# New distribution of the hidden units over partitions when the gate, up and down weights are loaded

A Trainium2 kernel in raw Bass, reviewed for correctness before it was run.

## The reference

~~~python
import numpy as np
import jax
import jax.numpy as jnp
def _softmax(x, axis=-1):
    return jax.nn.softmax(x, axis=axis)
def _gelu(x):
    return jax.nn.gelu(x, approximate=True)
def _silu(x):
    return jax.nn.silu(x)
def _sigmoid(x):
    return jax.nn.sigmoid(x)
def _layernorm(x, axis=-1, eps=1e-05):
    m = jnp.mean(x, axis=axis, keepdims=True)
    v = jnp.var(x, axis=axis, keepdims=True)
    return (x - m) / jnp.sqrt(v + eps)
def _scatter_add(tgt, idx, src, axis=0):
    return tgt.at[idx].add(src)
def _segment_sum(src, seg, n):
    return jax.ops.segment_sum(src, seg, n)
kernel_name = 'mk_prb_d1_jaxref_r4_40b166'
def setup_inputs(seed: int=0):
    np.random.seed(seed)
    _w = jnp.asarray
    def _L0_attn_setup():
        import jax, jax.numpy as jnp
        import numpy as np
        import math
        FACTOR = 1
        key = jax.random.key(seed)
        x = jax.random.normal(key, (8, 128, 1024), dtype=jnp.float32)
        return {'x': x}
    _L0_attn_in = _L0_attn_setup()
    def _L0_ffn_setup():
        import jax, jax.numpy as jnp
        import numpy as np
        _TRIPLES = [(1, 2, 3), (1, 4, 5), (1, 7, 6), (2, 4, 6), (2, 5, 7), (3, 4, 7), (3, 6, 5)]
        def _oct_struct():
            S = np.zeros((8, 8, 8), np.float32)
            S[0, 0, 0] = 1.0
            for i in range(1, 8):
                S[0, i, i] = 1.0
                S[i, 0, i] = 1.0
                S[i, i, 0] = -1.0
            for a, b, c in _TRIPLES:
                for x, y, z in ((a, b, c), (b, c, a), (c, a, b)):
                    S[x, y, z] = 1.0
                    S[y, x, z] = -1.0
            return jnp.asarray(S)
        S_OCT = _oct_struct()
        N_EMBD = 1024
        HIDDEN = 2732
        def ternary_dequant(W):
            scale = jnp.mean(jnp.abs(W))
            Wq = scale * jnp.clip(jnp.round(W / scale), -1.0, 1.0)
            return W + jax.lax.stop_gradient(Wq - W)
        def oct_ternary_linear(xp, W):
            Wq = ternary_dequant(W)
            M = jnp.einsum('jik,jod->koid', S_OCT, Wq)
            return jnp.einsum('...id,koid->...ko', xp, M)
        key = jax.random.key(seed)
        k1, k2, k3, k4 = jax.random.split(key, 4)
        B, T = (2, 512)
        d8, h8 = (N_EMBD // 8, HIDDEN // 8)
        std_in = 1.0 / np.sqrt(N_EMBD)
        std_h = 1.0 / np.sqrt(HIDDEN)
        return {'x': jax.random.normal(k1, (B, T, N_EMBD), jnp.float32), 'w_gate': jax.random.normal(k2, (8, h8, d8), jnp.float32) * std_in, 'w_up': jax.random.normal(k3, (8, h8, d8), jnp.float32) * std_in, 'w_down': jax.random.normal(k4, (8, d8, h8), jnp.float32) * std_h}
    _L0_ffn_in = _L0_ffn_setup()
    _d = {'L0_attn_x': _L0_attn_in['x'], 'L0_ffn_w_gate': _L0_ffn_in['w_gate'], 'L0_ffn_w_up': _L0_ffn_in['w_up'], 'L0_ffn_w_down': _L0_ffn_in['w_down']}
    _x0 = _d['L0_attn_x']
    _d['L0_attn_x'] = jax.random.normal(jax.random.fold_in(jax.random.key(seed), 1), (1, 2048, 1024), dtype=_x0.dtype)
    del _x0
    return _d
def reference(L0_attn_x, L0_ffn_w_gate, L0_ffn_w_up, L0_ffn_w_down):
    def _L0_attn_ref(x):
        import jax, jax.numpy as jnp
        import numpy as np
        import math
        FACTOR = 1
        B, C, L = x.shape
        xh = x[:, None]
        f = jnp.fft.rfft(xh, axis=-1)
        corr = jnp.fft.irfft(f * jnp.conj(f), n=L, axis=-1)
        top_k = int(FACTOR * math.log(L))
        weights, delay = jax.lax.top_k(corr, top_k)
        tmp_corr = jax.nn.softmax(weights, axis=-1)
        init_index = jnp.arange(L)
        idx = (init_index[None, None, None, None, :] + delay[..., None]) % L
        pattern = jnp.take_along_axis(xh[:, :, :, None, :], idx, axis=-1)
        delays_agg = jnp.sum(pattern * tmp_corr[..., None], axis=-2)
        return delays_agg[:, 0]
    def _L0_ffn_ref(x, w_gate, w_up, w_down):
        import jax, jax.numpy as jnp
        import numpy as np
        _TRIPLES = [(1, 2, 3), (1, 4, 5), (1, 7, 6), (2, 4, 6), (2, 5, 7), (3, 4, 7), (3, 6, 5)]
        def _oct_struct():
            S = np.zeros((8, 8, 8), np.float32)
            S[0, 0, 0] = 1.0
            for i in range(1, 8):
                S[0, i, i] = 1.0
                S[i, 0, i] = 1.0
                S[i, i, 0] = -1.0
            for a, b, c in _TRIPLES:
                for x, y, z in ((a, b, c), (b, c, a), (c, a, b)):
                    S[x, y, z] = 1.0
                    S[y, x, z] = -1.0
            return jnp.asarray(S)
        S_OCT = _oct_struct()
        N_EMBD = 1024
        HIDDEN = 2732
        def ternary_dequant(W):
            scale = jnp.mean(jnp.abs(W))
            Wq = scale * jnp.clip(jnp.round(W / scale), -1.0, 1.0)
            return W + jax.lax.stop_gradient(Wq - W)
        def oct_ternary_linear(xp, W):
            Wq = ternary_dequant(W)
            M = jnp.einsum('jik,jod->koid', S_OCT, Wq)
            return jnp.einsum('...id,koid->...ko', xp, M)
        B, T, D = x.shape
        xp = x.reshape(B, T, 8, D // 8)
        gate = oct_ternary_linear(xp, w_gate).reshape(B, T, -1)
        up = oct_ternary_linear(xp, w_up).reshape(B, T, -1)
        h = jax.nn.silu(gate) * up
        hp = h.reshape(B, T, 8, h.shape[-1] // 8)
        out = oct_ternary_linear(hp, w_down).reshape(B, T, D)
        return out
    x = L0_attn_x
    xn = _layernorm(x, axis=-1)
    x = x + _L0_attn_ref(xn) + _L0_ffn_ref(xn, L0_ffn_w_gate, L0_ffn_w_up, L0_ffn_w_down)
    return x
_drawn_inputs = setup_inputs
def setup_inputs(seed=0):
    import zlib
    import numpy as np
    out = dict(_drawn_inputs(seed))
    spreads = {}
    factors = {}
    for name, (base, spread) in spreads.items():
        noise = np.random.default_rng([zlib.crc32(name.encode()), seed]).standard_normal(out[name].shape)
        drawn = base * np.exp(spread * noise) if base else spread * noise
        out[name] = jnp.asarray(drawn.astype(out[name].dtype))
    for name, factor in factors.items():
        out[name] = (out[name] * factor).astype(out[name].dtype)
    return out
~~~

## The kernel before

This version passed the check below.

Parts that the change does not touch are left out, as marked.

~~~python
def octonion_ffn_attention_kernel(nc, x, w_gate, w_up, w_down, dft, lag, out):
    import concourse.bass as bass
    from concourse import mybir
    from contextlib import ExitStack
    F32, F16, I32 = mybir.dt.float32, mybir.dt.float16, mybir.dt.int32
    ALU, ACT, AX = mybir.AluOpType, mybir.ActivationFunctionType, mybir.AxisListType
    P = 128
    ROWS, D = x.shape
    NJ, HB, DB = w_gate.shape
    NC = 3
    REST = HB - 2 * P
    WIDE = (P, P, REST)
    LEFT = REST + REST % 2
    PAIR = 2 * LEFT
    T = 256
    NT = T // P
    G = ROWS // T
    NTILE = ROWS // P
    N_W = NJ * HB * DB
    EPS = 1e-5
    XS = 512.0
    HS = 2.0 ** -7
    POWER = 1.0 / 4096.0
    MARGIN = 112.0
    LAG_SCALE = 16.0
    NL = lag.shape[2]
    NQ = dft.shape[1]
    TOP = 6
    STEPS = 35
    FEW = 64
    UP_SPECTRAL = (((0, 0, 10), (0, 11, 12), (1, 1, 13), (1, 10, 11), (2, 4, 8), (2, 15, 14), (3, 5, 15), (3, 14, 9)),
                   ((0, 6, 12), (0, 7, 8), (1, 12, 13), (1, 13, 9), (2, 2, 14), (2, 3, 10), (3, 8, 15), (3, 9, 11)))
    UP_TERMS = (((0, 18, 1), (0, 19, 5), (1, 20, 3), (1, 23, 6), (2, 16, 2), (2, 21, 4), (3, 17, 7), (3, 22, 0)),
                ((0, 19, 1), (0, 20, 6), (1, 18, 4), (1, 23, 2), (2, 21, 0), (2, 22, 5), (3, 16, 7), (3, 17, 3)))
    DOWN_SPECTRAL = (((0, 2, 9), (0, 9, 13), (1, 3, 12), (1, 8, 8), (2, 6, 11), (2, 13, 15), (3, 7, 14), (3, 12, 10)),
                     ((0, 0, 15), (0, 11, 8), (1, 1, 9), (1, 10, 14), (2, 4, 13), (2, 15, 10), (3, 5, 11), (3, 14, 12)))
    DOWN_TERMS = (((0, 20, 2), (0, 23, 7), (1, 16, 1), (1, 17, 5), (2, 18, 3), (2, 21, 4), (3, 19, 6), (3, 22, 0)),
                  ((0, 21, 2), (0, 24, 4), (1, 19, 0), (1, 20, 7), (2, 22, 5), (2, 23, 1), (3, 18, 6), (3, 25, 3)))
    UP_EIGHTS = ((16, 0, 1, 1), (17, 1, 3, -1), (20, 4, 2, 1), (22, 6, 2, -1))
    DOWN_EIGHTS = ((16, 0, 4, 1), (20, 4, 2, -1), (22, 6, 2, 1), (24, 0, 2, -1))
    NS, NSD = 24, 26
    DIRECTS = 2
# ... lines 43 to 48 left out
    DIRECT = [[(k // 2, j, 4 * (i % 2) + i // 2, -sign if k == 6 else sign) for (j, i), (k, sign) in product.items() if k % 2 == Y] for Y in range(2)]
# ... lines 50 to 54 left out
    OPEN = len(opening)
    units = [u for u, _ in opening]
    SECOND = ("F' L00' *F' L01' G00 +L00' L11' +L01' L10' +G00 H0' +L11' L01 +L10' G01 H1' U00 +L01 +G01 L10 L00 +U00 L11 "
              "+L10 X0 +L00 G10 +L11 N0 H0 +G10 U01 +N0 +U01 H1 G11 X1 N1 +G11 U10 U11 +N1")
    STEADY = ("+U10' G01 +U11' G00 U01 +G01 L00 +G00 U00 +U01 L01 +L00 L10 +U00 L11 +L01 N0 +L10 G11 X0 +L11 +N0 +G11 H0 H1 "
              "F' G10 *F' X1 N1 +G10 U10 U11 +N1")
    FINAL = ("+U10' L11 +U11' G01 G00 +L11 U01 +G01 L10 +G00 U00 +U01 L01 +L10 N0 +U00 +L01 H1 L00 G11 +N0 +L00 +G11 F' H0 "
# ... lines 62 to 70 left out
    N = len(units)
# ... lines 72 to 90 left out
    LAST = len(h_units) - 1
    LAST_UNIT = h_units[LAST]
    CHUNKS = (0, 2, 1)
# ... lines 94 to 114 left out
    with ctx:
        def sb(name, shape, dt):
            return ctx.enter_context(nc.sbuf_tensor(name, shape, dt))
        def sem(name):
            return ctx.enter_context(nc.semaphore(name))
# ... lines 120 to 149 left out
        hv = sb("hv", [P, NT], F32)
        one_half = sb("one_half", [P, 1], F32)
        rr = sb("rr", [P, NT], F32)
        rs = sb("rs", [P, NTILE], F32)
        nmrs = sb("nmrs", [P, NTILE], F32)
        onep = sb("onep", [P, NTILE], F32)
        mh = sb("mh", [P, NT], F32)
        dmin = sb("dmin", [P, NTILE], F32)
        dots = sb("dots", [P, NTILE], F32)
        hb = sm
        flag = sb("flag", [P, 1], I32)
        raw = hop[:, :, :, :, :].rearrange("p a f l t -> p (a f l t)").bitcast(F32)
        stage = [raw[:, 7168:7168 + NJ * NC * DB], raw[:, 10240:10240 + NJ * NC * DB], raw[:, 13312:13312 + NJ * HB]]
        up_stage = [stage[m].rearrange("p (j c d) -> p j c d", j=NJ, c=NC) for m in range(2)]
        down_stage = stage[2].rearrange("p (j h) -> p j h", j=NJ)
        small = zx[:, :, :].rearrange("p t d -> p (t d)").bitcast(F16)
        wt = [small[:, 1024 * i:1024 * (i + 1)].rearrange("p (j d) -> p j d", j=NJ) for i in range(2)]
        tt = [small[:, 2048 + 1024 * i:3072 + 1024 * i].rearrange("p (k v d) -> p k v d", k=4, v=2) for i in range(2)]
        negated = {(0, 0): wd[:, 0:NJ, 2, :], (1, 0): wd[:, NJ:2 * NJ, 2, :], (0, 1): wd[:, 2 * NJ:3 * NJ, 2, :],
                   (1, 1): junk[:, :].rearrange("p (j d) -> p j d", j=NJ)}
        abs_junk = hop[:, 0, :, :, :].rearrange("p f l t -> p (f l t)")
        slow = raw
        slow_x = slow[:, 0:D]
        slow_out = slow[:, D:2 * D]
        slow_corr = slow[:, 2 * D:3 * D]
        slow_w = slow[:, 3 * D:4 * D]
        slow_xx = slow[:, 4 * D:6 * D]
        slow_acc = slow[:, 6 * D:7 * D]
        slow_junk = slow[:, 7 * D:8 * D]
        slow_mask = slow[:, 8 * D:9 * D]
        slow_top = slow[:, 9 * D:9 * D + 8]
        slow_neg = slow[:, 9 * D + 8:9 * D + 9]
        slow_st = slow[:, 9 * D + 16:9 * D + 32]
        acc = ctx.enter_context(nc.psum_tensor("acc", [P, 4, 2, 512], F32))
        def bank_pair(n, rows=P):
            return acc[0:rows, bank[n], :, :]
        x_in = [sem(f"x_in{t}") for t in range(NT)]; zx_in = [sem(f"zx_in{t}") for t in range(NT)]
        w_in = [sem(f"w_in{m}") for m in range(3)]; gate_rest = sem("gate_rest"); tab_in = sem("tab_in"); out_st = sem("out_st")
        const_done = sem("const_done"); padded = sem("padded"); pchain = sem("pchain"); zeroed = sem("zeroed"); row_zero = sem("row_zero"); table_in = sem("table_in")
        abs_done = [sem(f"abs_done{m}") for m in range(3)]
        total_mm = sem("total_mm"); total_read = sem("total_read"); thr_done = [sem(f"thr_done{m}") for m in range(3)]
        wt_mm = sem("wt_mm"); sign_done = sem("sign_done"); tern_done = sem("tern_done"); pairs_done = sem("pairs_done"); first_pairs = sem("first_pairs"); first_slots = sem("first_slots")
        slots_done = sem("slots_done"); eights_done = sem("eights_done"); scales_done = sem("scales_done")
        x_mm = sem("x_mm"); spec_mm = sem("spec_mm"); term_mm = sem("term_mm"); part_mm = sem("part_mm"); part_out = sem("part_out"); dft_mm = sem("dft_mm"); lag_mm = sem("lag_mm"); flag_mm = sem("flag_mm")
        copied = sem("copied"); l1_done = sem("l1_done"); y_done = sem("y_done")
        xhi_done = sem("xhi_done"); neg_done = sem("neg_done"); xhs_done = sem("xhs_done"); xlo_done = sem("xlo_done"); x_ready = sem("x_ready"); fold_done = sem("fold_done")
        left_silu_done = sem("left_silu_done"); left_done = sem("left_done"); turn_mm = sem("turn_mm"); turn_done = sem("turn_done")
        silu_done = sem("silu_done"); h_done = sem("h_done"); hhi_done = sem("hhi_done"); h_free = sem("h_free")
        hpair_done = sem("hpair_done"); hs_done = sem("hs_done"); hhs_done = sem("hhs_done"); h_ready = sem("h_ready")
        sum_done = sem("sum_done"); mean_done = sem("mean_done"); few_sum = sem("few_sum"); squared = sem("squared"); shift_done = sem("shift_done"); first_mean = sem("first_mean"); var_done = sem("var_done");
        newton = sem("newton"); scaled = sem("scaled"); power_of = sem("power_of"); refined = sem("refined"); half_set = sem("half_set"); ln_done = sem("ln_done"); onep_done = sem("onep_done"); norm_done = sem("norm_done"); dot_done = sem("dot_done"); dot_mult = sem("dot_mult")
        power_done = sem("power_done"); bound_done = sem("bound_done"); z_done = sem("z_done"); tail_mult = sem("tail_mult"); tail_high = sem("tail_high"); tail_odd = sem("tail_odd"); tail_pair = sem("tail_pair"); tail_sum = sem("tail_sum"); tail_ready = sem("tail_ready"); out_done = sem("out_done")
        chain = sem("chain"); flag_sum = sem("flag_sum"); flag_done = sem("flag_done"); dve_tick = sem("dve_tick")
        s_sem = {n: sem("slow_" + n) for n in ("x_in", "ex_in", "dve", "act", "st", "ob")}
        s_lag = sem("slow_lag"); s_add = sem("slow_add")
        x_rows = x.rearrange("(n p) d -> n p d", p=P)
        out_rows = out.rearrange("(n p) d -> n p d", p=P)
# ... lines 207 to 214 left out
        def dot_room(g, t):
            return xop[:, g % 2, 4 + 2 * t:6 + 2 * t, :, :].rearrange("p f l t -> p (f l t)").bitcast(F32)
        def last_operands(t, first, level):
            return xop[:, G % 2, first:first + 4, level, P * t:P * (t + 1)]
        def half_of(g, c, first, level):
            if (g, c) == (G - 1, 1):
                return by_tile(xop[:, G % 2, first:first + 4, level, :])
            a, b = halves[g, c]
            return hop[0:WIDE[c], a:b + 1:b - a, first:first + 4, level, :]
        def by_tile(a):
            return a.rearrange("p i (b t) -> p b i t", t=P)
        def left_h(u):
            slot = h_no[u[1], 2, u[2]] % 4
            return hx[:, slot, :, :].rearrange("p i t -> p (i t)")[:, 4 * LEFT * u[3]:4 * LEFT * (u[3] + 1)].rearrange("p (i e) -> p i e", i=4)
        def left_sums(u, kind):
            return bank_pair(place[u]).rearrange("p b (i t) -> p (b i) t", t=T)[:, :, LEFT * kind:LEFT * (kind + 1)]
        last_h = bank_pair(place[LAST_UNIT]).rearrange("p b (i t) -> p (b i) t", t=T)
        last_quarter = acc[:, bank[place[LAST_UNIT]], 0, 0:T]
        last_sums = bank_pair(place["N", G - 1, 1]).rearrange("p b (i t) -> p (b i) t", t=T)
        @block.sync
        def _(sp):
            def left_rows(m, w):
                sp.dma_start(up_stage[m][0:REST, :, 2, :], w[:, 2 * P:HB, :].rearrange("j p d -> p j d")).then_inc(w_in[m], 16)
            for t in range(NT):
                sp.dma_start(xr[:, t, :], x_rows[t, :, :]).then_inc(x_in[t], 16)
            sp.wait_ge(row_zero, 1)
            left_rows(0, w_gate)
            for j, signal in ((0, w_in[0]), (NJ // 2, gate_rest)):
                sp.dma_start(stage[0].rearrange("p (j e) -> p j e", j=NJ)[:, j:j + NJ // 2, 0:2 * DB],
                             w_gate[j:j + NJ // 2, 0:2 * P, :].rearrange("j (p c) d -> p j (c d)", c=2)).then_inc(signal, 16)
            sp.wait_ge(row_zero, 2)
            left_rows(1, w_up)
            sp.dma_start(stage[1].rearrange("p (j e) -> p j e", j=NJ)[:, :, 0:2 * DB],
                         w_up[:, 0:2 * P, :].rearrange("j (p c) d -> p j (c d)", c=2)).then_inc(w_in[1], 16)
            sp.dma_start(down_stage, w_down.rearrange("j o h -> o j h")).then_inc(w_in[2], 16)
            sp.dma_start(dft_sb[:, :, :], dft).then_inc(tab_in, 16)
            sp.dma_start(lag_sb[:, :, :], lag).then_inc(tab_in, 16)
            def load_x(g):
                sp.wait_ge(x_mm, x_no["X", g - 1, 1] + 1)
                sp.wait_ge(dot_done, NT * g)
                for t in range(NT):
                    sp.dma_start(xr[:, t, :], x_rows[NT * g + t, :, :]).then_inc(x_in[t], 16)
            load_x(1)
            load_x(2)
            sp.wait_ge(slots_done, len(slots_no))
            sp.wait_ge(eights_done, eights_no["T", 2, 2] + 1)
            for t in range(NT):
                sp.dma_start(zx[:, t, :], x_rows[t, :, :]).then_inc(zx_in[t], 16)
            for g in range(G):
                for t in range(NT):
# ... lines 265 to 268 left out
                    if k == NTILE - 1:
                        for i, left in enumerate((D // 2, T)):
                            sp.wait_ge(part_out, i + 1)
                            sp.dma_start(out_rows[k, :, left:D >> i], zx[:, t, left:D >> i]).then_inc(out_st, 16)
                    sp.wait_ge(out_done, k + 1)
                    sp.dma_start(out_rows[k, :, 0:left], zx[:, t, 0:left]).then_inc(out_st, 16)
                    if k == 0:
                        load_x(3)
                    if g < G - 1:
                        sp.wait_ge(out_st, 16 * (k + 1))
                        sp.dma_start(zx[:, t, :], x_rows[k + NT, :, :]).then_inc(zx_in[t], 16)
            sp.wait_ge(out_st, 16 * NTILE + 32)
            sp.nop()
        @block.tensor
        def _(pe):
# ... lines 284 to 398 left out
            def spectrum(u):
                take_banks(u)
                if u[1] == 0:
                    pe.wait_ge(tab_in, 32)
                pe.wait_ge(fold_done, u[1] + 1)
                pe.wait_ge(xhs_done, x_no["X", u[1], 0] + 1)
# ... lines 405 to 410 left out
            def lags(u):
                pe.wait_ge(power_done, f_no[u] + 1)
                for t in range(NT):
                    for m in range(NQ):
                        last = nc.tensor.matmul(acc[:, bank[place[u]], 1, NL * t:NL * (t + 1)], pw[:, m, P * t:P * (t + 1)], lag_sb[:, m, :],
                                                start=t == 0 and m == 0, stop=t == NT - 1 and m == NQ - 1)
                last.then_inc(lag_mm, 1)
            def weights(u, components=range(NJ)):
                _, m, c = u
                if 0 in components:
                    take_banks(u)
                    if c == 0:
                        pe.wait_ge(w_in[m], 32 if m < 2 else 16)
                elif m == 0 and c == 0:
                    pe.wait_ge(gate_rest, 16)
                for j in components:
                    if m < 2:
                        src, rows, cols = up_stage[m][0:WIDE[c], j, c, :], P, WIDE[c]
                    else:
                        src, rows, cols = down_stage[:, j, c:2 * P:2] if c < 2 else down_stage[:, j, 2 * P:HB], WIDE[c], DB
                    last = nc.tensor.transpose(acc[0:rows, bank[place[u]], j // 4, P * (j % 4):P * (j % 4) + cols], src,
                                               ident[0:src.shape[0], 0:src.shape[0]])
                if NJ - 1 in components:
                    last.then_inc(wt_mm, 1)
            def total(m, u):
                pe.wait_ge(abs_done[m], 4 if m == 0 else 1)
                if m == 1:
                    pe.wait_ge(silu_done, 1)
                nc.tensor.matmul(acc[:, bank[place[u]], 0, 0:4], ones[:, :], asum[:, m, :], start=True, stop=True).then_inc(total_mm, 1)
            def down(n, u, which, chunks=CHUNKS, banks=(0, 1), spots=range(4)):
                _, g, t = u
                table = DOWN_SPECTRAL if which == 0 else DOWN_TERMS
                seen = set()
                for c in chunks:
                    if which == 0:
                        later = max(h_no[g, c, 0], h_no[g, c, 1])
                        pe.wait_ge(h_ready, min(later + 1, LAST))
                        if later == LAST:
                            pe.wait_ge(tail_ready, t + 1)
                    for Y in range(2):
                        for i, (s, slot, form) in enumerate(table[Y]):
                            for level in range(2) if s // 2 in banks and s in spots else ():
                                at = T * (s % 2) + P * Y
                                dst = last_quarter[:, at:at + P] if spots == (0,) else acc[:, bank[n], s // 2, at:at + P]
                                last = nc.tensor.matmul(dst, operand(g, c, t, form, level),
# ... lines 456 to 565 left out
        def _(act):
# ... lines 567 to 571 left out
            def row_sum(g, t):
# ... lines 573 to 576 left out
                if g == 2:
                    act.wait_ge(l1_done, 16)
                nc.scalar.activation(dump(g), xr[:, t, :], ACT.Copy, accum_out=sm[:, k:k + 1]).then_inc(sum_done, 1)
                if t == NT - 1:
                    act.wait_ge(sum_done, k)
                    nc.scalar.activation(nm[:, NT * g:NT * g + NT], sm[:, NT * g:NT * g + NT], ACT.Copy, scale=-1.0 / D).then_inc(mean_done, 1)
            def row_var(g, t):
# ... lines 584 to 586 left out
                act.wait_ge(var_done, k)
                nc.scalar.activation(dump(g), xr[:, t, :], ACT.Square, bias=nm[:, k:k + 1], accum_out=vr[:, k:k + 1]).then_inc(var_done, 1)
            def dot_sum(g, t):
                k = NT * g + t
                act.wait_ge(dot_mult, k - 2 * NT + 1)
                act.wait_ge(dot_done, k)
                nc.scalar.activation(dj[:, :], dot_room(g, t), ACT.Copy, accum_out=dots[:, k:k + 1]).then_inc(dot_done, 1)
            def base(v):
                _, g, t = v
# ... lines 596 to 623 left out
                for t in range(NT):
                    k = NT * g + t
                    act.wait_ge(refined, i + 4 + t)
                    nc.scalar.activation(nmrs[:, k:k + 1], nm[:, k:k + 1], ACT.Copy, scale=rs[:, k:k + 1]).then_inc(refined, 1)
                nc.scalar.activation(onep[:, two], rs[:, two], ACT.Copy, bias=1.0).then_inc(ln_done, 1)
            def normalise(g, t):
                k = NT * g + t
                act.wait_ge(ln_done, g + 1)
                nc.scalar.activation(xr[:, t, :], xr[:, t, :], ACT.Identity, bias=nmrs[:, k:k + 1], scale=rs[:, k:k + 1]).then_inc(norm_done, 1)
            def absolute_gate(half):
                act.wait_ge(zeroed, 1)
                if half == 0:
                    act.wait_ge(w_in[0], 32)
                else:
                    act.wait_ge(gate_rest, 16)
                quarter = NJ * NC * DB // 4
                cols = slice((2 * half + 1) * quarter, (2 * half + 2) * quarter)
                nc.scalar.activation(abs_junk[:, cols], stage[0][:, cols], ACT.Abs, accum_out=asum[:, 0, 2 + half:3 + half]).then_inc(abs_done[0], 1)
            def absolute(m):
                act.wait_ge(w_in[m], 32 if m < 2 else 16)
                act.wait_ge(zeroed, 1)
                whole = NJ * NC * DB
                if m == 1:
                    act.wait_ge(abs_done[0], 4)
                    nc.scalar.activation(abs_junk[:, 0:whole], stage[1], ACT.Abs, accum_out=asum[:, 1, 0:1]).then_inc(abs_done[1], 1)
                else:
                    act.wait_ge(abs_done[1], 1)
                    nc.scalar.activation(abs_junk[:, 0:NJ * HB], stage[2], ACT.Abs, accum_out=asum[:, 2, 0:1]).then_inc(abs_done[2], 1)
            def signs(u):
                _, m, c = u
                k, n = t_no[u], place[u]
                rows, cols = (P, WIDE[c]) if m < 2 else (WIDE[c], DB)
                act.wait_ge(wt_mm, k + 1)
                act.wait_ge(thr_done[m], 1)
                if k >= 2:
                    act.wait_ge(tern_done, 2 * k - 2)
                if u == ("T", 2, 2):
                    act.wait_ge(pairs_done, slots_no["T", 2, 0] + 1)
                    act.wait_ge(eights_done, eights_no["T", 2, 0] + 1)
                for b in range(2):
                    nc.scalar.activation(wt[k % 2][0:rows, 4 * b:4 * b + 4, 0:cols],
                                         acc[0:rows, bank[n], b, :].rearrange("p (j d) -> p j d", j=4)[:, :, 0:cols],
                                         ACT.Sign, bias=thr[0:rows, m:m + 1]).then_inc(sign_done, 1)
            def negate(u):
                _, m, c = u
# ... lines 669 to 691 left out
            def odd_two(u):
# ... lines 693 to 703 left out
                else:
                    act.wait_ge(spec_mm, sums_no[u] + 1)
                nc.scalar.activation(pk[:, q % 2, :, 0:wide], pair[:, :, T:T + wide], ACT.Copy, scale=XS if u[0] == "X" else 1.0).then_inc(copied, 1)
            def x_high(u):
                act.wait_ge(x_mm, x_no[u] + 1)
# ... lines 709 to 740 left out
                    nc.scalar.activation(h[:, 0:3, :], gates[:, 0:3, :], ACT.Silu, scale=gsc[:, :])
                    nc.scalar.activation(h[:, 3, :], gates[:, 3, :], ACT.Silu, scale=ngsc[:, :]).then_inc(left_silu_done, 1)
                else:
                    nc.scalar.activation(h, gates, ACT.Silu, scale=gsc[:, :]).then_inc(left_silu_done, 1)
            def turned(u):
                m = h_no[u[1], 2, u[2]]
                act.wait_ge(turn_mm, turn_no[u] + 1)
                nc.scalar.activation(hx[0:LEFT, m % 4, :, :], bank_pair(place[u], LEFT).rearrange("p b (i t) -> p (b i) t", t=T), ACT.Copy).then_inc(turn_done, 1)
            def h_high(g, c, Y):
                m = h_no[g, c, Y]
                h = hx[0:WIDE[c], m % 4, :, :]
                if m == 0:
                    act.wait_ge(abs_done[2], 1)
                if m == LAST:
                    act.wait_ge(tail_pair, 2)
                    h = last_h
                elif c < 2:
                    act.wait_ge(h_done, u_no["U", g, c, Y] + 1)
                else:
                    act.wait_ge(turn_done, turn_no["H", g, Y] + 1)
                for v in free_after[g, c]:
                    act.wait_ge(term_mm, prod_no[v] + 1)
                if (g, c) == (G - 1, 1):
                    act.wait_ge(term_mm, last_read[G - 2] + 1)
                nc.scalar.activation(half_of(g, c, 4 * Y, 0), by_tile(h), ACT.Copy).then_inc(hhi_done, 1)
# ... lines 766 to 774 left out
            for t in range(NT):
                act.wait_ge(few_sum, t + 1)
                if t:
                    act.wait_ge(squared, t)
                nc.scalar.activation(junk[:, :].bitcast(mybir.dt.bfloat16), xr[:, t, :], ACT.Square, bias=nmrs[:, t:t + 1], scale=-float(FEW), accum_out=vr[:, t:t + 1]).then_inc(squared, 1)
            absolute_gate(0)
            normalise(0, 0)
# ... lines 782 to 1023 left out
            with act.If(rows_left > 0):
                act.wait_ge(out_st, 16 * NTILE + 32)
                with act.Fori(0, NTILE) as n:
                    act.dma_start(slow_x[:, :], x[bass.ds(P * n, P), :]).then_inc(s_sem["x_in"], 16)
# ... lines 1028 to 1036 left out
        def _(dve):
            count = [0]
            def link(ins):
                count[0] += 1
                ins.then_inc(chain, 1)
                dve.wait_ge(chain, count[0])
            dve.wait_ge(zeroed, 1)
            def thresholds(m, u):
# ... lines 1045 to 1068 left out
            def ternary(u):
# ... lines 1070 to 1072 left out
                for b in range(2):
                    dve.wait_ge(sign_done, 2 * k + b + 1)
                    nc.vector.scalar_tensor_tensor(val[:, 4 * b:4 * b + 4, :],
                                                   acc[0:rows, bank[n], b, :].rearrange("p (j d) -> p j d", j=4)[:, :, 0:cols],
                                                   thr[0:rows, m:m + 1], wt[k % 2][0:rows, 4 * b:4 * b + 4, 0:cols], ALU.is_gt, ALU.min).then_inc(tern_done, 1)
            def weight_slots(u):
                _, m, c = u
# ... lines 1080 to 1098 left out
            def dot(g, t):
# ... lines 1100 to 1103 left out
                nc.vector.scalar_tensor_tensor(dj[:, :], xr[:, t, 0:D // 2], 1.0, xr[:, t, D // 2:D], ALU.mult, ALU.mult,
                                               accum_out=dots[:, k:k + 1]).then_inc(dot_done, 1)
            def bound():
                dve.wait_ge(bound_done, G)
# ... lines 1108 to 1220 left out
            def x_low(u):
                four = bank_pair(place[u]).rearrange("p b (i t) -> p (b i) t", t=T)
                at = 4 * u[2]
                dve.wait_ge(xhi_done, x_no[u] + 1)
                nc.vector.scalar_tensor_tensor(xop[:, u[1] % 2, at:at + 4, 1, :], four, XS, xop[:, u[1] % 2, at:at + 4, 0, :], ALU.mult, ALU.subtract).then_inc(xlo_done, 1)
            def x_adds(u):
                first_adds(u)
                second_adds(u)
            def x_sums_low(u):
                at = NJ + 4 * u[2]
                dve.wait_ge(xhs_done, x_no[u] + 1)
                nc.vector.tensor_tensor(xop[:, u[1] % 2, at:at + 4, 1, :], bank_pair(place[u]).rearrange("p b (i t) -> p (b i) t", t=T),
                                        xop[:, u[1] % 2, at:at + 4, 0, :], ALU.subtract).then_inc(x_ready, 1)
            def product(u):
                m = h_no[hidden(u)]
# ... lines 1236 to 1257 left out
                    nc.vector.scalar_tensor_tensor(res[:, half:most], pair[:, half:most], osc[:, :], res[:, half:most], ALU.mult, ALU.add)
                    nc.vector.scalar_tensor_tensor(res[:, most:D], pair[:, most:D], nosc[:, :], res[:, most:D], ALU.mult, ALU.add).then_inc(part_out, 1)
                    dve.wait_ge(part_mm, 2)
                    nc.vector.scalar_tensor_tensor(res[:, T:half], pair[:, T:half], osc[:, :], res[:, T:half], ALU.mult, ALU.add).then_inc(part_out, 1)
                    dve.wait_ge(term_mm, prod_no[v] + 1)
                    nc.vector.scalar_tensor_tensor(res[:, 0:T], last_quarter, osc[:, :], res[:, 0:T], ALU.mult, ALU.add).then_inc(out_done, 1)
                else:
                    dve.wait_ge(term_mm, prod_no[v] + 1)
                    nc.vector.scalar_tensor_tensor(res[:, 0:most], pair[:, 0:most], osc[:, :], res[:, 0:most], ALU.mult, ALU.add)
                    nc.vector.scalar_tensor_tensor(res[:, most:D], pair[:, most:D], nosc[:, :], res[:, most:D], ALU.mult, ALU.add).then_inc(out_done, 1)
            def absolute_gate(half):
                if half == 0:
                    dve.wait_ge(w_in[0], 32)
                else:
                    dve.wait_ge(gate_rest, 16)
                quarter = NJ * NC * DB // 4
                cols = slice(2 * half * quarter, (2 * half + 1) * quarter)
                nc.vector.tensor_reduce(asum[:, 0, half:half + 1], stage[0][:, cols], AX.X, ALU.add, apply_absolute_value=True).then_inc(abs_done[0], 1)
            for t in range(NT):
                dve.wait_ge(x_in[t], 16)
                nc.vector.tensor_reduce(nmrs[:, t:t + 1], xr[:, t, 0:FEW], AX.X, ALU.add).then_inc(few_sum, 1)
                last = nc.vector.tensor_reduce(sm[:, t:t + 1], xr[:, t, :], AX.X, ALU.add)
            last.then_inc(sum_done, 1)
            dve.wait_ge(sum_done, 1)
            nc.vector.scalar_tensor_tensor(rr[:, :], sm[:, 0:NT], -float(FEW) / D, nmrs[:, 0:NT], ALU.mult, ALU.add).then_inc(shift_done, 1)
            dve.wait_ge(shift_done, 1)
            nc.vector.scalar_tensor_tensor(r0[:, :], rr[:, :], float(D) / FEW ** 2, rr[:, :], ALU.mult, ALU.mult).then_inc(shift_done, 1)
# ... lines 1285 to 1556 left out
        def _(pool):
            for m in range(2):
                nc.gpsimd.memset(up_stage[m][64:P, :, 2, :], 0.0).then_inc(row_zero, 1)
                pool.wait_ge(row_zero, m + 1)
            nc.gpsimd.memset(ident[:, :], 0.0).then_inc(pchain, 1)
            nc.gpsimd.memset(ones[:, :], 1.0).then_inc(const_done, 1)
            pool.wait_ge(pchain, 1)
            nc.gpsimd.affine_select(out=ident[:, :], in_=ident[:, :], compare_op=ALU.not_equal, fill=1.0, base=0,
                                    pattern=[[-1, P]], channel_multiplier=1).then_inc(const_done, 1)
            nc.gpsimd.memset(mh[:, :], -0.5).then_inc(pchain, 1)
            pool.wait_ge(pchain, 2)
            nc.gpsimd.memset(one_half[:, :], 0.5).then_inc(half_set, 1)
            nc.gpsimd.memset(asum[:, :, :], 0.0).then_inc(zeroed, 1)
            if LEFT > REST:
                nc.gpsimd.memset(wl[:, :, :, REST:LEFT], 0.0).then_inc(padded, 1)
            def rstd(g):
                two = slice(NT * g, NT * g + NT)
                pool.wait_ge(var_done, NT * g + NT)
                if g:
                    pool.wait_ge(ln_done, g)
                nc.gpsimd.tensor_scalar(vr[:, two], vr[:, two], 1.0 / D, EPS, ALU.mult, ALU.add).then_inc(newton, 1)
                pool.wait_ge(newton, 6 * g + 1)
                nc.gpsimd.tensor_tensor(r0[:, :], vr[:, two], mh[:, :], ALU.pow).then_inc(newton, 1)
                pool.wait_ge(newton, 6 * g + 2)
                nc.gpsimd.tensor_tensor(rr[:, :], r0[:, :], r0[:, :], ALU.mult).then_inc(newton, 1)
                pool.wait_ge(newton, 6 * g + 3)
                nc.gpsimd.tensor_tensor(rr[:, :], rr[:, :], vr[:, two], ALU.mult).then_inc(newton, 1)
                pool.wait_ge(newton, 6 * g + 4)
                nc.gpsimd.tensor_scalar(rr[:, :], rr[:, :], -0.5, 1.5, ALU.mult, ALU.add).then_inc(newton, 1)
                pool.wait_ge(newton, 6 * g + 5)
                nc.gpsimd.tensor_tensor(rs[:, two], r0[:, :], rr[:, :], ALU.mult).then_inc(newton, 1)
                pool.wait_ge(newton, 6 * g + 6)
                if g == 0:
                    pool.wait_ge(first_mean, 1)
                nc.gpsimd.tensor_tensor(nmrs[:, two], nm[:, two], rs[:, two], ALU.mult).then_inc(ln_done, 1)
                nc.gpsimd.tensor_scalar_add(onep[:, two], rs[:, two], 1.0).then_inc(onep_done, 1)
            rstd(0)
            first = wg[:, 0, :, 0:WIDE[0]]
            two = first[:, 2 * NJ:3 * NJ, :].rearrange("p (b i v) d -> p b i v d", b=2, i=2)
            s = tt[1][:, :, :, 0:WIDE[0]]
            pool.wait_ge(tern_done, 2)
            nc.gpsimd.tensor_tensor(s[:, 0:3:2, :, :], two[:, :, 0, :, :], two[:, :, 1, :, :], ALU.add)
            nc.gpsimd.tensor_tensor(s[:, 1:4:2, :, :], two[:, :, 0, :, :], two[:, :, 1, :, :], ALU.subtract).then_inc(first_pairs, 1)
            pool.wait_ge(first_pairs, 1)
            for op, (a, alu) in enumerate(((0, ALU.add), (0, ALU.subtract), (1, ALU.add), (1, ALU.subtract))):
                last = nc.gpsimd.tensor_tensor(first[:, 4 * op:4 * op + 4, :].rearrange("p (b v) d -> p b v d", b=2),
                                               s[:, a:a + 1, :, :].broadcast_to([P, 2, 2, WIDE[0]]), s[:, 2:4, :, :], alu)
            last.then_inc(first_slots, 1)
            def power(g):
                pool.wait_ge(scaled, 2 * (g - 1))
                nc.gpsimd.tensor_tensor(r0[:, :], vr[:, NT * g:NT * g + NT], mh[:, :], ALU.pow).then_inc(power_of, 1)
            for u in h_units[0:LAST]:
                g, c, Y = hidden(u)
                m = h_no[g, c, Y]
                if m == 0:
                    rstd(1)
                if m in power_before:
                    power(power_before[m])
                if m in dot_at:
                    of = dot_at[m]
                    pool.wait_ge(norm_done, NT * of + NT)
                    pool.wait_ge(term_mm, last_read[of - 2] + 1)
                    for t in range(NT):
                        nc.gpsimd.tensor_tensor(dot_room(of, t), xr[:, t, 0:D // 2], xr[:, t, D // 2:D], ALU.mult).then_inc(dot_mult, 1)
                rows = slice(0, WIDE[c])
                h = hx[rows, m % 4, :, :]
                if u[0] == "U":
                    pool.wait_ge(h_done, u_no[u] + 1)
                else:
                    pool.wait_ge(turn_done, turn_no[u] + 1)
                if m == 0:
                    pool.wait_ge(slots_done, slots_no["T", 0, 1] + 1)
                if m:
                    pool.wait_ge(hs_done, 2 * m)
                nc.gpsimd.tensor_tensor(hs[rows, 4:8:2, :], h[:, 0:4:2, :], h[:, 1:4:2, :], ALU.add)
                nc.gpsimd.tensor_tensor(hs[rows, 5:8:2, :], h[:, 0:4:2, :], h[:, 1:4:2, :], ALU.subtract).then_inc(hpair_done, 1)
                pool.wait_ge(hpair_done, m + 1)
                if m:
                    pool.wait_ge(h_ready, m)
                nc.gpsimd.tensor_tensor(hs[rows, 0:2, :], hs[rows, 4:6, :], hs[rows, 6:8, :], ALU.add).then_inc(hs_done, 1)
                nc.gpsimd.tensor_tensor(hs[rows, 2:4, :], hs[rows, 4:6, :], hs[rows, 6:8, :], ALU.subtract).then_inc(hs_done, 1)
                if m in power_at:
                    power(power_at[m])
                pool.wait_ge(hhi_done, m + 1)
                nc.gpsimd.tensor_tensor(half_of(g, c, 4 * Y, 1), by_tile(h), half_of(g, c, 4 * Y, 0), ALU.subtract).then_inc(h_free, 1)
                pool.wait_ge(hhs_done, m + 1)
                pool.wait_ge(hs_done, 2 * m + 2)
                nc.gpsimd.tensor_tensor(half_of(g, c, NJ + 4 * Y, 1), by_tile(hs[rows, 0:4, :]), half_of(g, c, NJ + 4 * Y, 0), ALU.subtract).then_inc(h_ready, 1)
def kernel(L0_attn_x, L0_ffn_w_gate, L0_ffn_w_up, L0_ffn_w_down):
    import numpy as _np
# ... lines 1647 to 1649 left out
    L, P = 1024, 128
# ... lines 1651 to 1668 left out
    args = [nc.dram_tensor(n, a.shape, _mybir.dt.from_np(a.dtype), kind="ExternalInput").ap() for n, a in arrays.items()]
    out = nc.dram_tensor("out_y", (2048, L), _mybir.dt.float32, kind="ExternalOutput").ap()
# ... lines 1671 to 1674 left out
~~~

## The change

The change reorders the 341 hidden units of each component so that weight rows arrive in longer contiguous runs. Partitions 0 to 79 hold three consecutive units each, partitions 80 to 127 hold two, and the last five units fill the third chunk of partitions 80 to 84. Gate and up rows are loaded straight into that order, and the first gate load no longer waits for the zero fill. The down weights arrive as two column ranges, and GPSIMD spreads the 101 tail columns so that every chunk is a stride-3 slice for the transposes.

~~~diff
--- before.py
+++ after.py
@@ -11,8 +11,12 @@
     REST = HB - 2 * P
     WIDE = (P, P, REST)
     LEFT = REST + REST % 2
     PAIR = 2 * LEFT
+    THIRDS = 80
+    SPLIT = NC * THIRDS
+    ENDS = HB - SPLIT
+    FIVE = REST - THIRDS
     T = 256
     NT = T // P
     G = ROWS // T
     NTILE = ROWS // P
@@ -158,11 +162,12 @@
         dots = sb("dots", [P, NTILE], F32)
         hb = sm
         flag = sb("flag", [P, 1], I32)
         raw = hop[:, :, :, :, :].rearrange("p a f l t -> p (a f l t)").bitcast(F32)
-        stage = [raw[:, 7168:7168 + NJ * NC * DB], raw[:, 10240:10240 + NJ * NC * DB], raw[:, 13312:13312 + NJ * HB]]
+        stage = [raw[:, i:i + NJ * NC * DB] for i in (7168, 10240, 13312)]
         up_stage = [stage[m].rearrange("p (j c d) -> p j c d", j=NJ, c=NC) for m in range(2)]
         down_stage = stage[2].rearrange("p (j h) -> p j h", j=NJ)
+        down_ends = raw[:, 6144:6144 + NJ * ENDS].rearrange("p (j h) -> p j h", j=NJ)
         small = zx[:, :, :].rearrange("p t d -> p (t d)").bitcast(F16)
         wt = [small[:, 1024 * i:1024 * (i + 1)].rearrange("p (j d) -> p j d", j=NJ) for i in range(2)]
         tt = [small[:, 2048 + 1024 * i:3072 + 1024 * i].rearrange("p (k v d) -> p k v d", k=4, v=2) for i in range(2)]
         negated = {(0, 0): wd[:, 0:NJ, 2, :], (1, 0): wd[:, NJ:2 * NJ, 2, :], (0, 1): wd[:, 2 * NJ:3 * NJ, 2, :],
@@ -183,9 +188,9 @@
         acc = ctx.enter_context(nc.psum_tensor("acc", [P, 4, 2, 512], F32))
         def bank_pair(n, rows=P):
             return acc[0:rows, bank[n], :, :]
         x_in = [sem(f"x_in{t}") for t in range(NT)]; zx_in = [sem(f"zx_in{t}") for t in range(NT)]
-        w_in = [sem(f"w_in{m}") for m in range(3)]; gate_rest = sem("gate_rest"); tab_in = sem("tab_in"); out_st = sem("out_st")
+        w_in = [sem(f"w_in{m}") for m in range(3)]; gate_rest = sem("gate_rest"); spread_done = sem("spread_done"); tab_in = sem("tab_in"); out_st = sem("out_st")
         const_done = sem("const_done"); padded = sem("padded"); pchain = sem("pchain"); zeroed = sem("zeroed"); row_zero = sem("row_zero"); table_in = sem("table_in")
         abs_done = [sem(f"abs_done{m}") for m in range(3)]
         total_mm = sem("total_mm"); total_read = sem("total_read"); thr_done = [sem(f"thr_done{m}") for m in range(3)]
         wt_mm = sem("wt_mm"); sign_done = sem("sign_done"); tern_done = sem("tern_done"); pairs_done = sem("pairs_done"); first_pairs = sem("first_pairs"); first_slots = sem("first_slots")
@@ -232,22 +237,29 @@
         last_quarter = acc[:, bank[place[LAST_UNIT]], 0, 0:T]
         last_sums = bank_pair(place["N", G - 1, 1]).rearrange("p b (i t) -> p (b i) t", t=T)
         @block.sync
         def _(sp):
-            def left_rows(m, w):
-                sp.dma_start(up_stage[m][0:REST, :, 2, :], w[:, 2 * P:HB, :].rearrange("j p d -> p j d")).then_inc(w_in[m], 16)
+            def pairs_of_units(m, w, j, signal):
+                sp.dma_start(up_stage[m][THIRDS:P, j, 0:2, :], w[j, SPLIT:SPLIT + 2 * (P - THIRDS), :].rearrange("j (p c) d -> p j c d", c=2)).then_inc(signal, 16)
+            def threes_of_units(m, w, j, signal):
+                sp.dma_start(up_stage[m][0:THIRDS, j, :, :], w[j, 0:SPLIT, :].rearrange("j (p c) d -> p j c d", c=NC)).then_inc(signal, 16)
+            def last_units(m, w):
+                sp.dma_start(up_stage[m][THIRDS:REST, :, 2, :], w[:, HB - FIVE:HB, :].rearrange("j p d -> p j d")).then_inc(w_in[m], 16)
             for t in range(NT):
                 sp.dma_start(xr[:, t, :], x_rows[t, :, :]).then_inc(x_in[t], 16)
+            first, rest, every = slice(0, NJ // 2), slice(NJ // 2, NJ), slice(0, NJ)
+            pairs_of_units(0, w_gate, first, w_in[0])
             sp.wait_ge(row_zero, 1)
-            left_rows(0, w_gate)
-            for j, signal in ((0, w_in[0]), (NJ // 2, gate_rest)):
-                sp.dma_start(stage[0].rearrange("p (j e) -> p j e", j=NJ)[:, j:j + NJ // 2, 0:2 * DB],
-                             w_gate[j:j + NJ // 2, 0:2 * P, :].rearrange("j (p c) d -> p j (c d)", c=2)).then_inc(signal, 16)
+            threes_of_units(0, w_gate, first, w_in[0])
+            last_units(0, w_gate)
+            pairs_of_units(0, w_gate, rest, gate_rest)
+            threes_of_units(0, w_gate, rest, gate_rest)
             sp.wait_ge(row_zero, 2)
-            left_rows(1, w_up)
-            sp.dma_start(stage[1].rearrange("p (j e) -> p j e", j=NJ)[:, :, 0:2 * DB],
-                         w_up[:, 0:2 * P, :].rearrange("j (p c) d -> p j (c d)", c=2)).then_inc(w_in[1], 16)
-            sp.dma_start(down_stage, w_down.rearrange("j o h -> o j h")).then_inc(w_in[2], 16)
+            last_units(1, w_up)
+            pairs_of_units(1, w_up, every, w_in[1])
+            threes_of_units(1, w_up, every, w_in[1])
+            sp.dma_start(down_stage[:, :, 0:SPLIT], w_down[:, :, 0:SPLIT].rearrange("j o h -> o j h")).then_inc(w_in[2], 16)
+            sp.dma_start(down_ends, w_down[:, :, SPLIT:HB].rearrange("j o h -> o j h")).then_inc(w_in[2], 16)
             sp.dma_start(dft_sb[:, :, :], dft).then_inc(tab_in, 16)
             sp.dma_start(lag_sb[:, :, :], lag).then_inc(tab_in, 16)
             def load_x(g):
                 sp.wait_ge(x_mm, x_no["X", g - 1, 1] + 1)
@@ -419,22 +431,26 @@
                 _, m, c = u
                 if 0 in components:
                     take_banks(u)
                     if c == 0:
-                        pe.wait_ge(w_in[m], 32 if m < 2 else 16)
+                        if m < 2:
+                            pe.wait_ge(w_in[m], 48)
+                        else:
+                            pe.wait_ge(w_in[m], 32)
+                            pe.wait_ge(spread_done, 2)
                 elif m == 0 and c == 0:
-                    pe.wait_ge(gate_rest, 16)
+                    pe.wait_ge(gate_rest, 32)
                 for j in components:
                     if m < 2:
                         src, rows, cols = up_stage[m][0:WIDE[c], j, c, :], P, WIDE[c]
                     else:
-                        src, rows, cols = down_stage[:, j, c:2 * P:2] if c < 2 else down_stage[:, j, 2 * P:HB], WIDE[c], DB
+                        src, rows, cols = down_stage[:, j, c:c + NC * (WIDE[c] - 1) + 1:NC], WIDE[c], DB
                     last = nc.tensor.transpose(acc[0:rows, bank[place[u]], j // 4, P * (j % 4):P * (j % 4) + cols], src,
                                                ident[0:src.shape[0], 0:src.shape[0]])
                 if NJ - 1 in components:
                     last.then_inc(wt_mm, 1)
             def total(m, u):
-                pe.wait_ge(abs_done[m], 4 if m == 0 else 1)
+                pe.wait_ge(abs_done[m], (4, 1, 2)[m])
                 if m == 1:
                     pe.wait_ge(silu_done, 1)
                 nc.tensor.matmul(acc[:, bank[place[u]], 0, 0:4], ones[:, :], asum[:, m, :], start=True, stop=True).then_inc(total_mm, 1)
             def down(n, u, which, chunks=CHUNKS, banks=(0, 1), spots=range(4)):
@@ -632,24 +648,28 @@
                 nc.scalar.activation(xr[:, t, :], xr[:, t, :], ACT.Identity, bias=nmrs[:, k:k + 1], scale=rs[:, k:k + 1]).then_inc(norm_done, 1)
             def absolute_gate(half):
                 act.wait_ge(zeroed, 1)
                 if half == 0:
-                    act.wait_ge(w_in[0], 32)
+                    act.wait_ge(w_in[0], 48)
                 else:
-                    act.wait_ge(gate_rest, 16)
+                    act.wait_ge(gate_rest, 32)
                 quarter = NJ * NC * DB // 4
                 cols = slice((2 * half + 1) * quarter, (2 * half + 2) * quarter)
                 nc.scalar.activation(abs_junk[:, cols], stage[0][:, cols], ACT.Abs, accum_out=asum[:, 0, 2 + half:3 + half]).then_inc(abs_done[0], 1)
             def absolute(m):
-                act.wait_ge(w_in[m], 32 if m < 2 else 16)
+                act.wait_ge(w_in[m], 48 if m < 2 else 32)
                 act.wait_ge(zeroed, 1)
                 whole = NJ * NC * DB
                 if m == 1:
                     act.wait_ge(abs_done[0], 4)
                     nc.scalar.activation(abs_junk[:, 0:whole], stage[1], ACT.Abs, accum_out=asum[:, 1, 0:1]).then_inc(abs_done[1], 1)
                 else:
                     act.wait_ge(abs_done[1], 1)
-                    nc.scalar.activation(abs_junk[:, 0:NJ * HB], stage[2], ACT.Abs, accum_out=asum[:, 2, 0:1]).then_inc(abs_done[2], 1)
+                    nc.scalar.activation(abs_junk[:, 0:NJ * SPLIT].rearrange("p (j h) -> p j h", j=NJ), down_stage[:, :, 0:SPLIT], ACT.Abs,
+                                         accum_out=asum[:, 2, 0:1]).then_inc(abs_done[2], 1)
+                    act.wait_ge(abs_done[2], 1)
+                    nc.scalar.activation(abs_junk[:, 0:NJ * ENDS].rearrange("p (j h) -> p j h", j=NJ), down_ends, ACT.Abs,
+                                         accum_out=asum[:, 2, 1:2]).then_inc(abs_done[2], 1)
             def signs(u):
                 _, m, c = u
                 k, n = t_no[u], place[u]
                 rows, cols = (P, WIDE[c]) if m < 2 else (WIDE[c], DB)
@@ -749,9 +769,9 @@
             def h_high(g, c, Y):
                 m = h_no[g, c, Y]
                 h = hx[0:WIDE[c], m % 4, :, :]
                 if m == 0:
-                    act.wait_ge(abs_done[2], 1)
+                    act.wait_ge(abs_done[2], 2)
                 if m == LAST:
                     act.wait_ge(tail_pair, 2)
                     h = last_h
                 elif c < 2:
@@ -1266,11 +1286,11 @@
                     nc.vector.scalar_tensor_tensor(res[:, 0:most], pair[:, 0:most], osc[:, :], res[:, 0:most], ALU.mult, ALU.add)
                     nc.vector.scalar_tensor_tensor(res[:, most:D], pair[:, most:D], nosc[:, :], res[:, most:D], ALU.mult, ALU.add).then_inc(out_done, 1)
             def absolute_gate(half):
                 if half == 0:
-                    dve.wait_ge(w_in[0], 32)
+                    dve.wait_ge(w_in[0], 48)
                 else:
-                    dve.wait_ge(gate_rest, 16)
+                    dve.wait_ge(gate_rest, 32)
                 quarter = NJ * NC * DB // 4
                 cols = slice(2 * half * quarter, (2 * half + 1) * quarter)
                 nc.vector.tensor_reduce(asum[:, 0, half:half + 1], stage[0][:, cols], AX.X, ALU.add, apply_absolute_value=True).then_inc(abs_done[0], 1)
             for t in range(NT):
@@ -1601,8 +1621,13 @@
             for op, (a, alu) in enumerate(((0, ALU.add), (0, ALU.subtract), (1, ALU.add), (1, ALU.subtract))):
                 last = nc.gpsimd.tensor_tensor(first[:, 4 * op:4 * op + 4, :].rearrange("p (b v) d -> p b v d", b=2),
                                                s[:, a:a + 1, :, :].broadcast_to([P, 2, 2, WIDE[0]]), s[:, 2:4, :, :], alu)
             last.then_inc(first_slots, 1)
+            pool.wait_ge(w_in[2], 32)
+            for c, wide, at in ((0, 2, 0), (2, 1, 2 * (P - THIRDS))):
+                count = (P if c < 2 else REST) - THIRDS
+                dst = down_stage[:, :, SPLIT:SPLIT + NC * count].rearrange("p j (e c) -> p j e c", c=NC)[:, :, :, c:c + wide]
+                nc.gpsimd.tensor_copy(dst, down_ends[:, :, at:at + wide * count].rearrange("p j (e c) -> p j e c", c=wide)).then_inc(spread_done, 1)
             def power(g):
                 pool.wait_ge(scaled, 2 * (g - 1))
                 nc.gpsimd.tensor_tensor(r0[:, :], vr[:, NT * g:NT * g + NT], mh[:, :], ALU.pow).then_inc(power_of, 1)
             for u in h_units[0:LAST]:
~~~

## The check

The check is the build for the chip, then a run in the instruction-level simulator with its race detector on. The run must end, and the outputs must be finite and agree with the reference within bounds. The ways it can end:

A. it passes
B. a data race: two accesses to the same memory (SBUF, PSUM or DRAM) that nothing orders, a PSUM bank conflict among them
C. a semaphore race: a wait that different increments can meet, or an increment or clear that is not ordered with a wait and can change what the wait sees
D. deadlock or hang: instructions wait on each other for ever, whether the build finds the cycle, the simulator stops, or the run times out
E. NaN or inf turns up in an output or on the way
F. wrong values: finite, but they differ from the reference by more than the check allows
G. a read of memory that was never written or still holds another tile's data, or an access out of bounds
H. the build refuses the kernel: no space, an operand or instruction that the hardware rules do not allow, or a check of the builder such as low-precision accumulation
I. the chip stops the program with an error

## The review, before the run

**Numbers.** HB = 341, REST = 85, SPLIT = 240, ENDS = 101, FIVE = 5. 240 + 2·48 + 5 = 341, so every unit has one place.

**Up and gate layout.**
- For p < 80, chunk c holds unit 3p+c.
- For p ≥ 80, chunks 0 and 1 hold unit 240+2(p-80)+c.
- Rows 80..84 of chunk 2 hold units 336..340.
- Rows 85..127 of chunk 2 keep the memset zeros, so the whole-tile Abs sums read no unwritten bytes.

**Down layout.**
- The transpose reads `down_stage[:, j, c:c + NC * (WIDE[c] - 1) + 1:NC]`, that is column 3p+c.
- Below 240 this is the unit itself.
- The first spread copy puts tail columns 0..95 at 240+3e+{0,1}, with e < 48.
- The second puts columns 96..100 at 240+3e+2, with e < 5.
- Both match the gate/up order. The highest column read is 382 of 384. Unwritten third columns (257 and up) are never read, because chunk 2 has 85 rows.

**Zero fill against loads.**
- The early `pairs_of_units(0, w_gate, first, ...)` writes chunks 0 and 1. The memset writes only `[64:P, :, 2, :]`, so the bytes are disjoint although interleaved.
- `threes_of_units` and `last_units` do overlap the memset rows. They are issued after `row_zero` 1 (gate) or 2 (up).

**Semaphore counts.**
- `w_in[0]`: pairs, threes and last make 48. `gate_rest`: 32. `w_in[1]`: 48. `w_in[2]`: 32.
- Every wait shown asks for the full total, so no partial count can be met by a different DMA.
- The second gate half reads `last_units` bytes through `w_in[0]`, which each engine has already waited for in its first half.
- `abs_done[2]` now reaches 2, and both `total` and `h_high` ask for 2. The intermediate wait for 1 orders the two writes to `abs_junk`.
- `spread_done` reaches 2, and PE waits for 2 before the down transposes.

**Deadlock.** The spread waits only for `w_in[2]`. SP issues those loads after `row_zero` 2, which Pool gives at its start. Pool's earlier waits (`var_done`, `first_mean`, `tern_done` 2) concern the first group and the first gate chunk, ahead of the down transposes. No cycle appears.

**Space.** Each half of `hop` is 2048 fp32 words, and the old stage already ended at 16040, so eight halves give 16384. The new `stage[2]` ends exactly there. `down_ends` covers 6144..6951, below `stage[0]` at 7168.

**Sum of absolute values.** Column 1 of `asum[:, 2, :]` is new. `total` multiplies all four zeroed columns for every m, so a sum over four columns in `thresholds` takes it in. That function is not shown. The 3-D input to an activation with `accum_out` should reduce over the whole free extent, as the accumulator adds along the free dimension.

**Build.** The loads have a four-dimensional view `p j c d`, where the old code merged `(c d)` by hand. c and d are contiguous on both sides, so three dimensions remain after merging. The Pool copies have three free dimensions and no partition offset. DMA may start at partition 80.

**Least trusted place: the lifetime of `down_ends`.**
- It lies in half 3 of `hop`, in forms 0..6, which `h_high` later writes. ACT's own reads are closed by `abs_done[2]` ≥ 2 at m = 0.
- Pool's read has no direct wait on the ACT side. It is ordered if ACT handles an earlier hidden unit's `hs` sums first, since `hs_done` follows the spread in Pool's queue.
- `h_high` at m = 0 waits for the Abs junk in half 0, which suggests that the first chunk takes low halves and that half 3 comes later. The `halves` table, and whether `dump` uses this region, are not shown.
- `down_stage` itself is safe: spread, then PE transposes, then the products that gate any later write.

**Numerics.** The order of the Abs sums changes by rounding only. The permutation is the same for all eight components and all three weights.

A 73%, B 8%, C 3%, D 3%, E 1%, F 5%, G 2%, H 4%, I 1%.

Forecast: A

## The result

The version passed the check. It also gave the right result on a Trainium2 chip.

## Which parts matter

Each of these was run through the same check:

- the change without its part at lines 643 to 651 (from `act.wait_ge(w_in[m], 32 if m < 2 else 16)`) of the kernel before: was refused by the build ("AssertionError: activation free size mismatch: AP[0] has 2728 elements per partition, AP[1] has 3072 elements per partition /   line 1692, in kernel: octonion_ffn_attention_kernel(nc, *args, out) /   line 581, in octonion_ffn_attention_kernel: @block.scalar")
- the change without its part at lines 753 to 1605 (from `act.wait_ge(abs_done[2], 1)`) of the kernel before: failed with a semaphore race ("SemaphoreRace: DVE (I-9139) waits for semaphore $104 w_in0 >= 32, which can be met by SP (I-54) (incremented it to 16), SP (I-56) (incremented it to 32) and also by SP (I-56) (incremented it to 32), SP (I-57) (incremented it to 48): on hardware the wait may pass after either.")

## Why

Two runs with a part left out decide two points. The rest is arithmetic on the printed lines together with the pass itself.

**Counts on the load semaphores.** The gate's first half now arrives as three DMAs on `w_in[0]`: pairs, threes and last units, making 48. DVE asks for all of it with `dve.wait_ge(w_in[0], 48)`.

One run left out the group that starts at h_high's `act.wait_ge(abs_done[2], 1)`. That group also covers the DVE waits and the Pool spread. It failed with a semaphore race: "DVE (I-9139) waits for semaphore $104 w_in0 >= 32", which the message says different SP increments can meet. So 32 was a complete count for two loads and is an ambiguous one for three.

The other waits follow the same rule: `gate_rest` 32, `w_in[1]` 48, `w_in[2]` 32. Leaving any one of them alone at its old value is not run.

**Shape of the down sum.** `stage[2]` grew from 8·341 = 2728 to 8·384 = 3072 columns. With the old `absolute` kept, the build refused: "AP[0] has 2728 elements per partition, AP[1] has 3072 elements per partition". The new code sums `down_stage[:, :, 0:SPLIT]` and `down_ends` separately, 240 + 101 = 341 columns per component. Columns that are never filled therefore stay out of the sum. The second sum goes to `asum[:, 2, 1:2]`, and `total` waits for `(4, 1, 2)[m]`, so 2 for the down weights.

**Zero fill.** Pool's memset writes only `up_stage[m][64:P, :, 2, :]`. The early pairs load writes chunks `0:2` on partitions 80 to 127, so it shares no byte with the memset. The threes and last-units loads do share bytes, and they stand after `sp.wait_ge(row_zero, 1)` for the gate and 2 for the up weights. Moving the gate's threes load above that wait would leave memset and load unordered on partitions 64 to 79; not run.

**One permutation for three weights.** Gate and up put unit 3p+c at partition p < 80, unit 240+2(p-80)+c in chunks 0 and 1 of partitions 80 to 127, and units 336 to 340 in chunk 2 of partitions 80 to 84. The spread puts tail columns 0 to 95 at 240+3e+{0,1} and columns 96 to 100 at 240+3e+2. The transpose slice `c:c + NC * (WIDE[c] - 1) + 1:NC` then reads the same unit at 3p+c. A wrong `at` in the second copy would pair hidden values with the wrong down weights; not run.

**Spread before transposes.** Each Pool copy adds 1 to `spread_done`. PE waits for 2 before chunk 0's down transposes; the other chunks have no such wait and rely on coming later in PE's program order, which lines left out fix. The copies themselves wait for `pool.wait_ge(w_in[2], 32)`.

**What is not settled.** `down_ends` lies in `hop`, which `h_high` later writes. ACT's own read of it is closed by `act.wait_ge(abs_done[2], 2)` at m = 0. What orders Pool's read before the overwriting write depends on lines left out, such as the `halves` table. The detector reported nothing, but the printed code does not name that order. No run isolates h_high's 2 or the spread.

## On a chip

The same version also gave the right result on a Trainium2 chip, so correctness there rests on that run and not on the simulator alone. DMA timing may vary: the Trainium skill's page "DMA: Bandwidth & Descriptors" says a completion count climbs engine by engine and only the full count means that the data has landed, which the new waits respect. Whether the longer runs make the loads faster is shown by nothing here.

## The review in hindsight

The review forecast A and was right. The deciding step was the semaphore tally: "Every wait shown asks for the full total, so no partial count can be met by a different DMA." The run that kept DVE's old threshold failed on exactly that rule.

Its end address for `stage[2]`, 13312 + 3072 = 16384, agrees with the 3072 elements in the builder's message. Its layout arithmetic ("240 + 2·48 + 5 = 341") is borne out by the pass.

It named the lifetime of `down_ends` as the least trusted place and closed it only conditionally, through `hs_done` and a guess about which half the first chunk takes. That was fair, since `halves` is left out. The condition cannot cover a write by `h_high` at m = 0, because there is no earlier hidden unit; for that case the review relied on the guess alone.

## What to carry to other kernels

When a load is split into more DMAs on one semaphore, recount the total and raise every wait that has to cover that load, on every engine. An old threshold that was once the full count can then be met by different DMAs, as the race detector reported here. When a staging buffer gains padding, check each whole-buffer reduction over it for matching size and for columns that nothing writes.
